# A change to a kernel

A Trainium2 kernel in raw Bass. Each change is traced through the code before it is run; then its result is given, and at the end why.

## The inputs

From the reference program:

~~~python
kernel_name = 'mk_xattn_ffn_d4_seqx_r8_a8e6a6'
~~~

The reference program's inputs, by name, type and shape:

~~~text
x: float32 [4, 512, 128]
ctx_1024: float32 [4, 77, 128]
mask_1xSxS2_ff0: float32 [1, 512, 77]
mask_BxSxS2_bk0: bool [4, 512, 77]
L0_xattn_fm_w: float32 [8, 8]
L0_xattn_fm_b: float32 [8]
L0_xattn_fc_w: float32 [128, 256]
L0_xattn_fc_b: float32 [128]
L0_ffn_Wg: float32 [128, 8]
L0_ffn_Ws1: float32 [128, 256]
L0_ffn_Ws3: float32 [128, 256]
L0_ffn_Ws2: float32 [256, 128]
L0_ffn_We1: float32 [8, 128, 256]
L0_ffn_We3: float32 [8, 128, 256]
L0_ffn_We2: float32 [8, 256, 128]
L1_xattn_Wq: float32 [128, 128]
L1_xattn_bq: float32 [128]
L1_xattn_Wk: float32 [128, 128]
L1_xattn_bk: float32 [128]
L1_xattn_Wv: float32 [128, 128]
L1_xattn_bv: float32 [128]
L1_xattn_Wo: float32 [128, 128]
L1_xattn_bo: float32 [128]
L1_ffn_gate_w: float32 [8, 128]
L1_ffn_gate_b: float32 [8]
L1_ffn_w1: float32 [8, 128, 512]
L1_ffn_b1: float32 [8, 512]
L1_ffn_w2: float32 [8, 512, 128]
L1_ffn_b2: float32 [8, 128]
L2_xattn_kernel_q: float32 [1, 1, 128, 128]
L2_xattn_kernel_k: float32 [1, 1, 128, 128]
L2_xattn_kernel_v: float32 [1, 1, 128, 128]
L2_xattn_bias_q: float32 [128]
L2_xattn_bias_k: float32 [128]
L2_xattn_bias_v: float32 [128]
L2_ffn_W1: float32 [512, 128]
L2_ffn_b1: float32 [512]
L2_ffn_W2: float32 [128, 512]
L2_ffn_b2: float32 [128]
L2_ffn_scale: float32 []
L3_xattn_Wq: float32 [128, 128]
L3_xattn_Wkv: float32 [128, 256]
L3_xattn_Wproj: float32 [128, 128]
L3_xattn_bproj: float32 [128]
L3_ffn_ln1_g: float32 [128]
L3_ffn_ln1_b: float32 [128]
L3_ffn_ln2_g: float32 [128]
L3_ffn_ln2_b: float32 [128]
L3_ffn_wq: float32 [128, 128]
L3_ffn_bq: float32 [128]
L3_ffn_wk: float32 [128, 128]
L3_ffn_bk: float32 [128]
L3_ffn_wv: float32 [128, 128]
L3_ffn_bv: float32 [128]
L3_ffn_wo: float32 [128, 128]
L3_ffn_bo: float32 [128]
L3_ffn_gate_w: float32 [128, 8]
L3_ffn_gate_b: float32 [8]
L3_ffn_w1: float32 [8, 128, 512]
L3_ffn_b1: float32 [8, 512]
L3_ffn_w2: float32 [8, 512, 128]
L3_ffn_b2: float32 [8, 128]
~~~

## The kernel

This version passes the check below. Parts that the changes do not touch are left out, as marked.

~~~python
from contextlib import ExitStack
from itertools import islice
import numpy as np
import concourse.bass as bass
from concourse import mybir
F32 = mybir.dt.float32
F32R = mybir.dt.float32r
BF16 = mybir.dt.bfloat16
U8 = mybir.dt.uint8
I32 = mybir.dt.int32
ALU = mybir.AluOpType
ACT = mybir.ActivationFunctionType
AX = mybir.AxisListType.X
NB, S, D, NK, NH = 4, 512, 128, 77, 16
NKP = NK + 1
# ... lines 16 to 36 left out
    def at(self, *key):
        return self.sem, self.place[key] if Signal.sure else 0
    def all(self):
        return self.sem, self.total
# ... lines 41 to 45 left out
    def wait_ge(self, sem, value):
        if value and self.met.get(sem.name, 0) < value:
            self.met[sem.name] = value
            self.e.wait_ge(sem, value)
# ... lines 50 to 63 left out
    def only(self, places, paired=False):
# ... lines 65 to 87 left out
def weave(*streams):
    def time(k):
        s, n = streams[k], at[k]
        if isinstance(s[1], list):
            return s[1][min(n, len(s[1]) - 1)]
        return n / s[1] + (s[2] if len(s) > 2 else 0)
    at, live = [0] * len(streams), set(range(len(streams)))
    while live:
        k = min(live, key=lambda i: (time(i), i))
        try:
            next(streams[k][0])
            at[k] += 1
        except StopIteration:
            live.remove(k)
# ... lines 102 to 115 left out
def program(nc, A, out):
    with ExitStack() as ctx:
# ... lines 118 to 123 left out
        def mm(e, o, l, r, first=True, last=True):
            return e.matmul(o, l, r, start=first, stop=last, skip_group_check=True)
# ... lines 126 to 134 left out
        KB = sb("KB", 3 * 2048, F32R)
# ... lines 136 to 142 left out
        VB = sb("VB", 2 * 1028)
# ... lines 144 to 152 left out
        ones = sb("ones", 128)
        msk = sb("msk", 48)
# ... lines 155 to 165 left out
        negI = sb("negI", 4 * NK + 4, BF16)
# ... lines 167 to 188 left out
        KNv = [[KN[:, 0:512], KN[:, 512:1024]], [KB[:, 3072:3584], KB[:, 3584:4096]]]
        QS = [QB[:, 512 * n:512 * n + 512] for n in range(3)]
        KS = [[KB[:, 1024 * n + 512 * m:1024 * n + 512 * m + 512] for m in range(2)] for n in range(3)]
        MXs = [KB[:, 4096 + 16 * n:4112 + 16 * n] for n in range(2)]
        MTs = [KB[:, 4608 + 128 * n:4736 + 128 * n] for n in range(2)]
# ... lines 194 to 197 left out
        MTc = [KB[:, 2464 + 512 * n:2976 + 512 * n] for n in range(2)]
        MXc = [KB[:, 3488 + 512 * n:4000 + 512 * n].rearrange("p (t c) -> p t c", t=4) for n in range(2)]
# ... lines 200 to 203 left out
        SEL = KB[:, 4512:5024].rearrange("p (r k) -> p r k", r=4)
        EK = [CX[:, 9120 + CK * n:9120 + CK * n + CK].rearrange("p (b k) -> p b k", b=4) for n in range(2)]
        vall = VB[:, 0:2048].rearrange("p (b h c) -> p b h c", b=4, h=16)
# ... lines 207 to 214 left out
        bv0 = OC[0:NK, 0:256]
# ... lines 216 to 228 left out
        rowf3 = [VB[:, 0:1028], VB[:, 1028:2056], RB[:, 6144:7172]]
# ... lines 230 to 273 left out
        class Att:
            def __init__(self, vd, scale, wq, wk, wv, wo, bq, bk, bv, n0, ready, expo=False, mask=False):
                self.vd, self.scale, self.nq = vd, scale, vd // 8
                self.wq, self.wk, self.wv, self.wo, self.bq, self.bk, self.bv = wq, wk, wv, wo, bq, bk, bv
                self.n0, self.ready, self.expo, self.mask = n0, ready, expo, mask
                self.rows = [msk[:, 36 + r % 2:37 + r % 2] if expo else msk[:, 32 + r:33 + r] for r in range(4)]
# ... lines 280 to 284 left out
        a0 = Att(16, 1.0 / float(np.sqrt(np.float32(128))), two(wv0), two(wv0), wvp, two(S0[:, 1024:1280]),
                 cols[:, 0:1], cols[:, 0:1], bv0, 0, "l0", expo=True)
        a1 = Att(8, r8, one(w1v[:, 0:128]), one(w1v[:, 128:256]), w1v[:, 256:384], one(w1v[:, 384:512]),
                 cols[:, 2:3], cols[:, 6:7], bias[0:NK, 640:768], 1, "l1")
        a3 = Att(8, float(8 ** -0.5), one(w3[:, 0:128]), one(w3[:, 128:256]), w3[:, 256:384], one(w3[:, 384:512]),
                 None, None, None, 2, "l3x", mask=True)
        class Self:
            vd, scale, ready = 8, r8, "l3s"
# ... lines 293 to 296 left out
        att = {"l0x": a0, "l1x": a1, "l3x": a3}
# ... lines 298 to 307 left out
        ld = {n: signal("ld_" + n, 16) for n in
              ("l0", "l0b", "ctx", "c", "x0", "x1", "x2", "x3", "c2", "rb", "cb", "l0f", "l1", "l2", "zero", "zero3",
               "l1f", "l2w", "l3x", "l3f", "l1b", "l3s", "zc", "l2m", "c3", "c0", "zero0")}
# ... lines 311 to 340 left out
        init, lnd, normed, qsplit, ksplit, kcD = signal("init"), signal("lnd"), signal("normed"), signal("qsplit"), signal("ksplit"), signal("kcD")
# ... lines 342 to 347 left out
        pinit, rstd, xrow = signal("pinit"), signal("rstd"), signal("xrow")
# ... lines 349 to 387 left out
        before = {2: 0, 3: 1, 8: 2, 9: 3, 10: 8, 11: 9, 20: 10, 21: 11, 22: 20, 23: 21}
        def mx_free(key):
            return mxT.at(before[key[0]]) if key[0] in before else init.at("mxc")
# ... lines 391 to 411 left out
        def tensor(e, w):
# ... lines 413 to 425 left out
            def norm(i):
                return none()
            def prepare(a):
                w.wait_ge(*ld[a.ready].all())
                w.wait_ge(*ld["ctx"].all())
                if a.expo:
                    w.wait_ge(*init.at("blk"))
                for c in range(a.nq):
                    k, free = banks.take(kact, a.n0, c)
                    w.wait_ge(*free)
                    mm(e, PS[:, k, 0:CK], a.wk[:, c, :], CT[:, :]).then_inc(*kproj(a.n0, c))
                    banks.hold(k)
                    yield
                    banks.free(k)
                yield
                n = NH * a.vd
                if a.expo:
                    w.wait_ge(*init.at("wvp"))
                for b in range(NB):
                    k, free = banks.take(vprep, a.ready, b)
                    w.wait_ge(*free)
                    mm(e, PS[0:NK, k, 0:n], CT[:, NKP * b:NKP * b + NK], a.wv).then_inc(*vproj(a.ready, b))
                    banks.hold(k)
                    yield
                    banks.free(k)
            def front(i):
# ... lines 452 to 455 left out
                elif kind == "l2f":
# ... lines 457 to 502 left out
            def back(i):
# ... lines 504 to 506 left out
                elif kind == "l2f":
# ... lines 508 to 510 left out
            def values(i, r):
# ... lines 512 to 514 left out
                w.wait_ge(*pinit.at("pt"))
# ... lines 516 to 523 left out
            def cross_back(i):
# ... lines 525 to 527 left out
                w.wait_ge(*init.at("sel"))
                for r in range(4):
                    M = NK if (b, r) == (3, 3) else 128
# ... lines 531 to 534 left out
                    for j in range(4):
                        w.wait_ge(*banks.take_at(4 + j, expd, i, r, j))
                        if not a.mask:
                            mm(e, PS[0:M, 4 + j, :], a.kmw[32 * j:32 * j + 32, 308 * b + NK * r:308 * b + NK * r + M], Q[32 * j:32 * j + 32, r * a.nq // 4, :], True, False)
# ... lines 539 to 541 left out
                    for j in range(4):
                        m = mm(e, PS[0:M, 4 + j, :], SEL[32 * j:32 * j + 32, r, 0:M], MTc[i % 2][32 * j:32 * j + 32, :], False, not a.mask)
# ... lines 544 to 553 left out
            def finish(a, key, fixed):
                nc2 = NH * a.vd // 128
# ... lines 556 to 586 left out
            def gate(b):
# ... lines 588 to 603 left out
                w.wait_ge(*pinit.at("ones"))
                R = rt[:, 512 * (i % 2):512 * (i % 2) + 448]
                mm(e, PS[:, k, 0:32], tri[:, :], R[:, 280:312], True, False)
                mm(e, PS[:, k, 0:32], ones[:, :], P0[b // 2][:, 32 * (b % 2):32 * (b % 2) + 32], False, True).then_inc(*logit(i, "rank"))
# ... lines 608 to 632 left out
            def place0(g):
# ... lines 634 to 636 left out
                mm(e, PS[:, k, 0:8], ones[:, :], P0[g][:, 64:72]).then_inc(*e0("count", g))
# ... lines 638 to 687 left out
            def route(b):
# ... lines 689 to 707 left out
                w.wait_ge(*pinit.at("ones"))
                R = rt[:, 512 * (b % 2):512 * (b % 2) + 512]
                mm(e, PS[:, k, 0:32], tri[:, :], R[:, 120:152], True, False)
                mm(e, PS[:, k, 0:32], ones[:, :], prev[:, 32 * b:32 * b + 32], False, True).then_inc(*logit("r", b, "rank"))
# ... lines 712 to 748 left out
            def l2_prepare():
# ... lines 750 to 755 left out
                for b in range(NB):
                    m = mm(e, PS[0:NK, k, 128 * b:128 * b + 128], CT[:, NKP * b:NKP * b + NK], S2v[:, 256:384])
# ... lines 758 to 765 left out
            def l2x_back(i):
# ... lines 767 to 771 left out
                mm(e, PS[0:NK, k, :], KP[:, NKP * b:NKP * b + NK], QP[:, 512 * (i % 2):512 * (i % 2) + 512]).then_inc(*pe2(i, "s"))
# ... lines 773 to 778 left out
                for t in range(4):
                    m = mm(e, PS[:, k, 128 * t:128 * t + 128], P[0:NK, 128 * t:128 * t + 128], VP[0:NK, 128 * b:128 * b + 128])
# ... lines 781 to 853 left out
            def first(s):
# ... lines 855 to 905 left out
            def route3(b):
# ... lines 907 to 932 left out
                mm(e, PS[:, k, 0:32], ones[:, :], P3[b // 3][:, 32 * (b % 3):32 * (b % 3) + 32], False, True).then_inc(*e3("rank", b))
# ... lines 934 to 955 left out
            def place3(g):
# ... lines 957 to 959 left out
                mm(e, PS[:, k, 0:8], ones[:, :], P3[g][:, 32 * len(BG[g]):32 * len(BG[g]) + 8]).then_inc(*e3("count", g))
# ... lines 961 to 999 left out
            def hook(name, places=()):
                if name == "banks":
                    banks.only(places)
                elif name == "self":
                    banks.only(range(7), True)
                elif name == "experts3":
                    banks.only(range(8))
            order(norm, ahead, front, back, tail, prepare, route, capacity, l2_prepare, self_norms, first, second, maxima, third, fourth, tail4,
                  route3, place3, experts3, gate, shared, place0, experts0, gather0, hook)
        def scalar(e, w):
# ... lines 1010 to 1015 left out
            def norm(i):
                return none()
            def prepare(a):
                for c in range(a.nq):
                    yield
                    P = PS[:, banks.of(kact, a.n0, c), 0:CK].rearrange("p (b k) -> p b k", b=4)
                    w.wait_ge(*kproj.at(a.n0, c))
                    if a.n0:
                        w.wait_ge(*kcA.at(a.n0 - 1, 0))
                        w.wait_ge(*kcD.at(a.n0 - 1, 0))
                    if a.expo:
                        w.wait_ge(*init.at("bq"))
                        e.activation(EK[c], P, ACT.Exp, bias=a.bk, scale=1.0).then_inc(*kact(a.n0, c))
                    elif a.bk is None:
                        e.activation(EK[c], P, ACT.Copy).then_inc(*kact(a.n0, c))
                    else:
                        w.wait_ge(*ld["cb"].all())
                        e.activation(EK[c], P, ACT.Identity, bias=a.bk, scale=1.0).then_inc(*kact(a.n0, c))
                    w.wait_ge(*kact.at(a.n0, c))
                    w.wait_ge(*ld["c"].all())
                    if a.n0 == 2:
                        w.wait_ge(*scored.at(3, 3, 3))
                    for r in range(1, 4 // a.nq, 2):
                        r += c * 4 // a.nq
                        m = e.activation(a.km[:, :, r, :], EK[c][:, :, 0:NK], ACT.Copy, scale=a.rows[r])
                    m.then_inc(*kcA(a.n0, c))
                yield
                for b in range(NB):
                    yield
                    if a.expo:
                        n = NH * a.vd
                        w.wait_ge(*vprep.at(a.ready, b))
                        E = slot[8 + b % 2]
                        e.activation(vall[0:NK, b, :, 0:a.vd], E[0:NK, 0:n].rearrange("p (h c) -> p h c", c=a.vd), ACT.Exp).then_inc(*vact(b))
            def front(i):
# ... lines 1051 to 1059 left out
                elif kind == "l2f":
# ... lines 1061 to 1063 left out
            def ahead(i):
# ... lines 1065 to 1070 left out
                for c in range(a.nq):
# ... lines 1072 to 1074 left out
                    if a.expo:
                        w.wait_ge(*init.at("bq"))
                        e.activation(Q[:, c, :], P, ACT.Exp, bias=a.bq, scale=1.0).then_inc(*qact(i, c))
                    elif a.bq is None:
# ... lines 1079 to 1095 left out
            def back(i):
                kind, b = units[i]
                if kind == "l2x":
# ... lines 1099 to 1102 left out
                    e.activation(slot[s][0:NK, :], PS[0:NK, banks.of(act2, i, "s"), :], ACT.Relu, bias=0.0,
                                 scale=1.0 / float(np.sqrt(np.float32(128)))).then_inc(*act2(i, "s"))
                    yield from idle(2)
                elif kind == "l2f":
# ... lines 1107 to 1116 left out
            def cross_back(i):
                a = att[units[i][0]]
                for r in range(4):
                    for j in range(4):
                        s, free = aslots.take(weighed, i, r, j)
                        w.wait_ge(*free)
                        w.wait_ge(*pinit.at("pt"))
                        w.wait_ge(*scored.at(i, r, j))
                        e.activation(slot[s][0:NK, :], PS[0:NK, 4 + j, :], ACT.Exp, bias=0.0, scale=a.scale).then_inc(*expd(i, r, j))
# ... lines 1126 to 1128 left out
            def finish(a, key):
                nc2 = NH * a.vd // 128
# ... lines 1131 to 1227 left out
            def self_norms(b):
# ... lines 1229 to 1235 left out
                for n, (N, bias_) in enumerate(((QN[b % 2], a4.bq), (KNv[b % 2], a4.bk))):
# ... lines 1237 to 1239 left out
                    elif b == 1:
                        w.wait_ge(*finT.at(23, 3))
                        w.wait_ge(*scored.at(23, 3, 3))
                    elif b >= 2:
# ... lines 1244 to 1246 left out
            def first(s):
# ... lines 1248 to 1311 left out
            order(norm, ahead, front, back, tail, prepare, route, capacity, l2_prepare, self_norms, first, second, maxima, third, fourth, tail4,
                  route3, place3, experts3, gate, shared, place0, experts0, gather0, lambda *a: None)
        def vector(e, w):
            def layernorm(src, dst, par, key, ready, free, step=128):
                s6 = st[:, 24 * par:24 * par + 24]
                s2 = mv[:, 8 * par:8 * par + 8].rearrange("p (t c) -> p t c", t=4)
                var, inv = ve[:, 8 * par:8 * par + 4], ve[:, 8 * par + 4:8 * par + 8]
                w.wait_ge(*ready)
                for t in range(4):
                    m = e.bn_stats(s6[:, 6 * t:6 * t + 6], src[:, 128 * t:128 * t + 128])
                m.then_inc(*lnd(*key, "s"))
                yield
                w.wait_ge(*lnd.at(*key, "s"))
                for t in range(4):
                    m = e.bn_aggr(s2[:, t, :], s6[:, 6 * t:6 * t + 6])
                m.then_inc(*lnd(*key, "a"))
                w.wait_ge(*lnd.at(*key, "a"))
                e.tensor_scalar(var, s2[:, :, 1], EPS, None, ALU.add).then_inc(*lnd(*key, "v"))
                yield from idle(2)
                w.wait_ge(*rstd.at(*key))
                w.wait_ge(*free)
                for t in range(4):
                    m = e.tensor_scalar(dst[:, step * t:step * t + 128], src[:, 128 * t:128 * t + 128], s2[:, t, 0:1], inv[:, t:t + 1],
                                        ALU.subtract, ALU.mult)
                m.then_inc(*normed(*key))
                yield
            def norm(i):
                kind, b = units[i]
                if i >= 18 and i < 20:
                    w.wait_ge(*lq[i % 2].at(i - 2))
                if i >= 20 and i < 22:
                    w.wait_ge(*lq[i % 2].at(i - 2))
                yield from layernorm(Xb[b], H0[b] if kind == "l0f" else Hv[i % 2], i % 2, (i,), x_at(i), own_free(i))
            def prepare(a):
                for c in range(a.nq):
                    yield
                    w.wait_ge(*kact.at(a.n0, c))
                    w.wait_ge(*ld["c"].all())
                    if a.n0 == 2:
                        w.wait_ge(*scored.at(3, 3, 3))
                    for r in range(0, 4 // a.nq, 2):
                        r += c * 4 // a.nq
                        m = e.tensor_scalar(a.km[:, :, r, :], EK[c][:, :, 0:NK], a.rows[r], None, ALU.mult)
                    m.then_inc(*kcD(a.n0, c))
                yield
                vd, n = a.vd, NH * a.vd
# ... lines 1358 to 1365 stand in the diff
                    k = banks.of(vprep, a.ready, b)
                    src = PS[0:NK, k, 0:n].rearrange("p (h c) -> p h c", c=vd)
                    dst = vall[0:NK, b, :, 0:vd]
                    if a.expo:
                        if b >= 2:
                            w.wait_ge(*vact.at(b - 2))
                        w.wait_ge(*init.at("bv"))
                        m = e.tensor_tensor(slot[8 + b % 2][0:NK, 0:n], PS[0:NK, k, 0:n], a.bv, ALU.add)
                    elif a.bv is None:
                        m = e.tensor_copy(dst, src)
                    else:
                        w.wait_ge(*ld["rb"].all())
                        m = e.tensor_tensor(dst, src, a.bv.rearrange("p (h c) -> p h c", c=vd), ALU.add)
                    m.then_inc(*vprep(a.ready, b))
            def front(i):
                kind, b = units[i]
                if kind not in att:
                    yield from idle(2)
                if kind == "l2x":
                    yield
                elif kind == "l2f":
                    par = i % 2
                    yield from idle(3)
                    w.wait_ge(*pe2.at(i, "w1"))
                    if i >= 18:
                        w.wait_ge(*pe2.at(i - 2, "down"))
                    w.wait_ge(*capD.at(7))
                    w.wait_ge(*ld["cb"].all())
                    w.wait_ge(*ld["l2w"].all())
                    e.scalar_tensor_tensor(W1x[:, 512 * par:512 * par + 512], PS[:, banks.of(dve2, i, "w1"), :], cols[:, 12:13],
                                           S2v[:, 384:896], ALU.mult, ALU.add).then_inc(*dve2(i, "w1"))
                    yield
                    w.wait_ge(*pe2.at(i, "w2"))
                    e.scalar_tensor_tensor(W2x[:, 512 * par:512 * par + 512], PS[:, banks.of(dve2, i, "w2"), :], cols[:, 12:13],
                                           S2v[:, 896:1408], ALU.mult, ALU.add).then_inc(*dve2(i, "w2"))
                else:
                    yield from cross_front(i)
            def ahead(i):
                yield from idle(att[units[i][0]].nq + 1)
            def cross_front(i):
                kind, b = units[i]
# ... lines 1407 to 1411 left out
                for t in range(4):
                    w.wait_ge(*raw.at(i, t))
                    o = M[:, t, :].rearrange("p (i c) -> p i c", i=4)[:, :, 0:4]
                    e.tensor_reduce(o, PS[:, 0:4, 0:308].rearrange("p i (r k) -> p i r k", k=NK), AX, ALU.max).then_inc(*rmax(i, t))
# ... lines 1416 to 1420 left out
                    e.tensor_scalar(m4, m4.bitcast(F32), 0.0, None, ALU.max).then_inc(*rmax(i, "all"))
# ... lines 1422 to 1429 left out
            def back(i):
                kind, b = units[i]
                if kind == "l2x":
# ... lines 1433 to 1436 left out
                    e.tensor_tensor(P[0:NK, :], P[0:NK, :], mkf[0:NK, :], ALU.add).then_inc(*dve2(i, "s"))
# ... lines 1438 to 1440 left out
                elif kind == "l2f":
# ... lines 1442 to 1461 left out
            def finish(a, key, par, dst, row, x1=None):
                vd, nc2 = a.vd, NH * a.vd // 128
                for j in range(4):
# ... lines 1465 to 1467 left out
                    if x1 is not None:
                        w.wait_ge(*xone.at(*key))
                        e.tensor_tensor(R, O[:, :, vd], x1[:, j, :], ALU.add).then_inc(*den_(*key, j, "d"))
                        w.wait_ge(*den_.at(*key, j, "d"))
                        e.reciprocal(R, R).then_inc(*den_(*key, j))
                    else:
                        e.reciprocal(R, O[:, :, vd]).then_inc(*den_(*key, j))
# ... lines 1475 to 1477 left out
                    e.tensor_tensor(ON[:, 256 * j:256 * j + NH * vd].rearrange("p (h c) -> p h c", c=vd), O[:, :, 0:vd],
                                    R.rearrange("p (h o) -> p h o", o=1).broadcast_to((128, NH, vd)), ALU.mult).then_inc(*onorm(*key, j))
# ... lines 1480 to 1495 left out
            def picked(key, L, R, n):
# ... lines 1497 to 1506 left out
                e.tensor_tensor(r, r, v4(rev[:, :]), ALU.mult).then_inc(*route_(*key, n + 2))
# ... lines 1508 to 1514 left out
            def gate(b):
# ... lines 1516 to 1529 left out
                e.scalar_tensor_tensor(L2, oh1, -BIG, L, ALU.mult, ALU.add).then_inc(*route_(i, 7))
# ... lines 1531 to 1534 left out
                w.wait_ge(*init.at("p0"))
# ... lines 1536 to 1553 left out
                e.tensor_scalar(T[:, 0:4], T[:, 0:4], 3.0, None, ALU.mult).then_inc(*route_(i, 19))
# ... lines 1555 to 1557 left out
                e.tensor_tensor(w0[b].rearrange("p (a t) -> p a t", a=2), gv.rearrange("p (a t) -> p a t", a=2),
                                T[:, 4:8].rearrange("p (o t) -> p o t", o=1).broadcast_to((128, 2, 4)), ALU.mult).then_inc(*route_(i, "w"))
                yield
            def shared(b):
                i = 4 + b
                for c in range(2):
# ... lines 1564 to 1566 left out
                    e.tensor_tensor(P, P, PS[:, banks.of(glu, i, c), :], ALU.mult).then_inc(*glu(i, c))
# ... lines 1568 to 1570 left out
                e.scalar_tensor_tensor(Xb[b], PS[:, banks.of(mixed, i), :], 1.0 / 3.0, Xb[b], ALU.mult, ALU.add).then_inc(*mixed(i))
            def place0(g):
# ... lines 1573 to 1586 left out
                e.tensor_tensor(v8(cmp_), wide(nt), v8(c_low), ALU.mult).then_inc(*route_(*key, 3))
# ... lines 1588 to 1590 left out
                e.tensor_scalar(b128, base, 128.0, -1.0, ALU.mult, ALU.add).then_inc(*route_(*key, 5))
                yield
                for b in (2 * g, 2 * g + 1):
# ... lines 1594 to 1600 left out
                    e.tensor_tensor(P, picks, C.rearrange("p (o x) -> p o x", o=1).broadcast_to((128, 2, 32)), ALU.mult).then_inc(*route_(*key, 7, b))
# ... lines 1602 to 1615 left out
            def experts0():
                def turn0(q):
                    yield
                def up(i):
                    w.wait_ge(*a0e.at("s", i))
                    P = hid0[i % 3]
                    e.tensor_tensor(P, P, PS[:, banks.of(d0e, "h", i), 256:512], ALU.mult).then_inc(*d0e("h", i))
# ... lines 1623 to 1638 left out
            def gather0(b):
# ... lines 1640 to 1643 left out
                for n in range(2):
                    if n:
                        w.wait_ge(*comb.at("one", b))
                    for t in range(4):
                        x = Xb[b][:, 128 * t:128 * t + 128]
                        m = e.scalar_tensor_tensor(x, G0[b][n][:, 128 * t:128 * t + 128], w0[b][:, 4 * n + t:4 * n + t + 1], x, ALU.mult, ALU.add)
                    m.then_inc(*(comb(b) if n else comb("one", b)))
                yield
            def route(b):
# ... lines 1653 to 1684 left out
                w.wait_ge(*pinit.at("prev"))
# ... lines 1686 to 1697 left out
                e.tensor_scalar(C2, psl2, CAP + 0.5, 10000.0, ALU.is_gt, ALU.mult).then_inc(*route_(*key, 10))
# ... lines 1699 to 1701 left out
                e.tensor_tensor(C, C, oh1, ALU.mult).then_inc(*route_(*key, 12))
# ... lines 1703 to 1709 left out
            def capacity():
# ... lines 1711 to 1724 left out
                def down(x):
# ... lines 1726 to 1735 left out
                    for n, (_, c) in enumerate(CP):
                        e.scalar_tensor_tensor(o[0:c, n, 128:256], o[0:c, n, 0:128], o[0:c, n, 256:257], o[0:c, n, 128:256],
                                               ALU.mult, ALU.add).then_inc(*capV("r", x, n))
# ... lines 1739 to 1747 left out
            def l2_prepare():
# ... lines 1749 to 1751 left out
                vb = bias[0:NK, 768:896].rearrange("p (o d) -> p o d", o=1).broadcast_to((NK, 4, 128))
                e.tensor_tensor(VP[0:NK, :].rearrange("p (b d) -> p b d", b=4), PS[0:NK, banks.of(dve2, "v"), :].rearrange("p (b d) -> p b d", b=4),
                                vb, ALU.add).then_inc(*dve2("v"))
                w.wait_ge(*dve2.at("v"))
                e.tensor_scalar(VP[0:NK, :], VP[0:NK, :], 0.0, None, ALU.max).then_inc(*dve2("v"))
                yield
            def self_norms(b):
# ... lines 1759 to 1766 left out
                w.wait_ge(*(weighed.at("s", 4 * b - 5, 3) if b >= 2 else init.at("v4")))
# ... lines 1768 to 1777 left out
            def first(s):
# ... lines 1779 to 1796 left out
            def route3(b):
# ... lines 1798 to 1812 left out
                w.wait_ge(*init.at("p3"))
# ... lines 1814 to 1828 left out
            def place3(g):
# ... lines 1830 to 1846 left out
                e.tensor_tensor(v8(low), wide(nt), v8(c_low), ALU.mult).then_inc(*route_(*key, 3))
# ... lines 1848 to 1851 left out
                e.tensor_scalar(b128, base, 128.0, -1.0, ALU.mult, ALU.add).then_inc(*route_(*key, 5))
                yield
                for b in BG[g]:
# ... lines 1855 to 1860 left out
                    e.tensor_tensor(C, C, oh, ALU.mult).then_inc(*route_(*key, 7, b))
# ... lines 1862 to 1881 left out
                w.wait_ge(*route_.at(*key, 12))
                e.tensor_tensor(Q.rearrange("p (i c e) -> p i c e", c=4, e=8),
                                T.rearrange("p (i o e) -> p i o e", o=1, e=8).broadcast_to((128, n, 4, 8)),
                                b1t[:, 32:64].rearrange("p (o e c) -> p o c e", o=1, c=4).broadcast_to((128, n, 4, 8)), ALU.mult).then_inc(*route_(*key, 13))
                yield
                w.wait_ge(*route_.at(*key, 13))
                e.tensor_reduce(BS[g], Q.rearrange("p (i e) -> p i e", e=8), AX, ALU.add).then_inc(*route_(*key, "bias"))
                yield
            def experts3():
                def turn3(q):
                    yield
                    n = quads3[q][2]
                    w.wait_ge(*q3x[q % 4].at(q))
                    e.tensor_scalar(to3[:, 4 * q:4 * q + n], raws3[q % 4][:, 0:n, 256], 4096.0, None, ALU.add).then_inc(*d3e("to", q))
                    w.wait_ge(*d3e.at("to", q))
                    e.tensor_copy(ints[:, 4 * q:4 * q + n], to3[:, 4 * q:4 * q + n])
                def up(i):
                    if i % 2 == 0:
                        g = quads3[tiles3[i][0]][0]
                        w.wait_ge(*e3.at("u", i))
                        w.wait_ge(*p3_free("d", i))
                        w.wait_ge(*route_.at("p3", g, "bias"))
                        k = banks.of(d3e, "u", i)
                        for c in range(4):
                            m = e.tensor_scalar(slot[3 + i % 3][:, 128 * c:128 * c + 128], PS[:, k, 128 * c:128 * c + 128],
                                                CT[:, 4 * i + c:4 * i + c + 1], 0.0, ALU.add, ALU.max)
                        m.then_inc(*d3e("u", i))
                    yield
                def down(i):
                    yield
                    q, t = tiles3[i]
                    s = slice(128 * t, 128 * t + 128)
                    w.wait_ge(*e3.at("d", i))
                    w.wait_ge(*o3_free(q))
                    e.tensor_tensor(slot[6 + q % 2][:, s], PS[:, banks.of(resid, "out", i), 0:128], raws3[q % 4][:, t, 128:256], ALU.add).then_inc(*resid("out", i))
                    if t == quads3[q][2] - 1:
                        resid.also("o", q)
                yield from steps3(up, turn3, down)
            def hook(name, *a):
                if name == "masks":
                    w.wait_ge(*ld["l2"].all())
                    w.wait_ge(*pinit.at("mkb"))
# ... lines 1924 to 1929 stand in the diff
                        vz = v.rearrange("p (g c) -> p g c", c=32)
                        e.memset(vz[:, :, 9:32], 0.0)
                        m = e.memset(vz[:, :, 8:9], 1.0)
                    m.then_inc(*init("v4"))
                elif name == "self":
                    w.wait_ge(*vproj.at("l3x", 3))
                    e.memset(P3[0][:, 0:8], 0.0)
                    e.memset(P3[1][:, 0:8], 0.0).then_inc(*init("p3"))
# ... lines 1938 to 1943 stand in the diff
            blk = S0[:, 768:1024].rearrange("p (a e) -> p a e", e=8)
            e.tensor_tensor(blk, blk, F8, ALU.mult).then_inc(*init("blk"))
            w.wait_ge(*init.at("blk"))
            w.wait_ge(*ld["l0b"].all())
            e.tensor_tensor(cols[:, 0:1], cols[:, 0:1], cols[:, 1:2], ALU.mult).then_inc(*init("bq"))
            for c in range(2):
                m = e.tensor_copy(wvp[:, 128 * c:128 * c + 128].rearrange("p (j i e) -> p j i e", j=2, i=4),
# ... lines 1951 to 1962 stand in the diff
            def layernorm(par, key):
                yield
                w.wait_ge(*lnd.at(*key, "v"))
                w.wait_ge(*pinit.at("half"))
                e.tensor_tensor(ve[:, 8 * par + 4:8 * par + 8], ve[:, 8 * par:8 * par + 4], nh[:, :], ALU.pow).then_inc(*rstd(*key))
                yield from idle(3)
            def add_row(x, row, key):
                r = bias[:, 128 * row:128 * row + 128].rearrange("p (o d) -> p o d", o=1).broadcast_to((128, 4, 128))
                v = x.rearrange("p (t d) -> p t d", t=4)
                w.wait_ge(*ld["rb"].all())
                w.wait_ge(*normed.at(*key))
                e.tensor_tensor(v, v, r, ALU.add).then_inc(*xrow(*(key if key[0] != "s" else ("y", key[1]))))
            def norm(i):
                kind, b = units[i]
                yield from layernorm(i % 2, (i,))
                if kind in rows:
                    add_row(Xb[b], rows[kind], (i,))
            def ahead(i):
                kind, b = units[i]
                yield
                yield
                if not att[kind].mask:
                    return
                Q = queries_at(i)[:, 0, :]
                w.wait_ge(*qact.at(i, 0))
                w.wait_ge(*(qw1[(i - 1) % 2].at(i - 1, 2) if i > 20 else (None, 0)))
                e.tensor_copy(QHL[0], Q).then_inc(*split("qhi", i))
                w.wait_ge(*split.at("qhi", i))
                e.tensor_tensor(QHL[1], Q, QHL[0].bitcast(F32), ALU.subtract).then_inc(*split("qlo", i))
            def prepare(a):
                if not a.mask:
                    return
                yield
                yield
                w.wait_ge(*kact.at(a.n0, 0))
                e.tensor_copy(KHL[0], CX[:, 9120:9120 + CK]).then_inc(*split("khi", a.n0))
                w.wait_ge(*split.at("khi", a.n0))
                e.tensor_tensor(KHL[1], CX[:, 9120:9120 + CK], KHL[0].bitcast(F32), ALU.subtract).then_inc(*split("klo", a.n0))
                yield
            def route(b):
                yield from layernorm(2, ("r", b))
                r = row1[b % 2]
# ... lines 2005 to 2086 left out
            def hook(name, *a):
                if name == "self":
                    w.wait_ge(*scored.at(23, 3, 3))
                    for n in range(3):
                        e.memset(KB[:, 1024 * n:1024 * n + 1024].bitcast(F32), 0.0).then_inc(*pinit("ks", n))
            nothing = lambda *a: none()
            e.memset(nh[:, :], -0.5).then_inc(*pinit("half"))
            e.memset(ones[:, :], 1.0).then_inc(*pinit("ones"))
            e.memset(prev[:, 0:8], 0.0).then_inc(*pinit("prev"))
            e.memset(PT[:, 0:4096], 0.0).then_inc(*pinit("pt"))
            e.memset(negI[:, :], 0.0)
            e.memset(mkb[:, :], 0.0).then_inc(*pinit("mkb"))
            order(norm, ahead, nothing, nothing, nothing, prepare, route, capacity, nothing, self_norms, nothing, nothing, nothing, nothing, nothing, tail4,
                  route3, place3, experts3, nothing, nothing, place0, nothing, gather0, hook)
        def sync(e, w):
            def load(name, dst, src):
                e.dma_start(dst, src).then_inc(*ld[name]())
            def front(i):
# ... lines 2105 to 2113 left out
                elif kind == "l2x":
                    yield
                elif kind == "l3x":
# ... lines 2117 to 2159 left out
            def first(s):
# ... lines 2161 to 2166 left out
                w.wait_ge(*pinit.at("ks", s % 3))
# ... lines 2168 to 2267 left out
            def hook(name, *a):
                if name == "l0f0":
                    w.wait_ge(*vproj.at("l0", 3))
                    load("l2w", S2[:, :], A["l2_w"])
                elif name == "l1x0":
                    for q in q0in:
                        w.wait_ge(*q.all())
                    w.wait_ge(*e0.at("d", 2 * NT0 - 1))
                    load("l1f", w1e, A["l1_w1"].rearrange("e p n -> p e n"))
                    w.wait_ge(*route_.at("p0", 1, "te"))
                    load("l3x", w3[:, 0:512], A["l3x_w"])
                    for b in range(NB):
                        w.wait_ge(*comb.at(b))
                    load("l1f", w2e, A["l1_w2"].rearrange("e (c p) n -> p e c n", p=128))
                elif name == "l1x":
                    w.wait_ge(*outp.at(11))
                    load("l1b", b2r, A["l1_b2r"])
                elif name == "capacity":
                    for q in eo:
                        w.wait_ge(*q.all())
                    for b in range(NB):
                        e.dma_start(Xb[b].rearrange("p (t d) -> p t d", t=4), x1[S * b:S * b + S, :].rearrange("(t p) d -> p t d", p=128)).then_inc(*xl[b](b))
                    load("l3s", w4[:, 0:512], A["l3s_w"])
                elif name == "l2m":
                    w.wait_ge(*capD.at(7))
                    load("l2m", mkf[0:NK, :], A["mfT"])
                    keys(2)
                elif name == "l3x1":
                    w.wait_ge(*dve2.at(19, "w2"))
                    load("c3", C3[:, 0:128], A["c_3"])
                    for b in range(NB):
                        for n in range(2):
                            load("zc", zqk[n][b].rearrange("(a r) c -> a r c", r=32)[:, 24:32, :], A["c_z"][n])
# ... lines 2301 to 2305 left out
            load("c", msk[:, :], A["c_mask"])
            x_in(0)
            load("c", ident[:, :], A["c_ident"])
            load("l0b", OC[0:NK, 0:512], A["fm_br"])
# ... lines 2310 to 2320 left out
            load("l2", mk8[0:NK, :], A["mbT"])
# ... lines 2322 to 2325 left out
            w.wait_ge(*init.at("ot"))
# ... lines 2327 to 2339 left out
            order(nothing, ahead, front, nothing, nothing, nothing, route, capacity, nothing, self_norms, first, nothing, maxima, nothing, nothing,
                  nothing, nothing, nothing, experts3, nothing, nothing, nothing, experts0, nothing, hook)
# ... lines 2342 to 2372 left out
                if i == NT[0]:
                    yield from down(i - 2)
                    yield from down(i - 1)
                    yield from turn3(Q3[0])
                if i < N3:
                    yield from up(i)
                    q, t = tiles3[i]
                    if t == 1 and q + 1 not in (Q3[0], len(quads3)):
                        yield from turn3(q + 1)
                if i >= 2 and i not in (NT[0], NT[0] + 1):
                    yield from down(i - 2)
        def order(norm, ahead, front, back, tail, prepare, route, capacity, l2_prepare, self_norms, first, second, maxima, third, fourth, tail4,
                  route3, place3, experts3, gate, shared, place0, experts0, gather0, hook):
            FRONT = {"l2x": 3, "l2f": 6}
            BACK = {"l2x": 3, "l2f": 5}
            RING = {8: [4, 5], 9: [1], 12: range(8), 20: [4, 5, 6, 7], 21: [1]}
            def cross(i):
                return 0 <= i < 24 and units[i][0] in att
            def run(i, *more, norm_at=(0.1, 0.3, 0.32, 0.5, 0.55), ahead_at=(0.62, 0.82, 0.89)):
                if i in RING:
                    hook("banks", RING[i])
                first = i in (0, 8, 12, 20)
                streams = []
                if cross(i) and first:
                    streams.append((ahead(i), [0.0, 0.01, 0.02]))
                if i < 24:
                    streams.append((front(i), [0.03, 0.25, 0.5, 0.75, 0.95] if cross(i) else FRONT[units[i][0]]))
                if cross(i - 1) and i != 12:
                    streams.append((back(i - 1), [0.06, 0.31, 0.38, 0.56, 0.63, 0.81, 0.84]))
                elif i not in (0, 8, 12):
                    n = BACK[units[i - 1][0]]
                    streams.append((back(i - 1), 2 * n, 0.05) if i == 20 else (back(i - 1), [0.2, 0.45, 0.87, 1.2]) if n == 3 else (back(i - 1), n, 0.2))
                if cross(i - 2) and i not in (12, 13):
                    two = att[units[i - 2][0]].nq == 2
                    if 10 <= i <= 12:
                        at = [0.12, 0.15, 0.2, 0.32, 0.34, 0.4] + ([0.41, 0.46] if two else [0.46])
                    else:
                        at = [0.12, 0.4, 0.44, 0.66, 0.7, 0.86] + ([0.9, 0.97] if two else [0.97])
                    streams.append((tail(i - 2), at))
                if i < 23 and i != 11:
                    streams.append((norm(i + 1), list(norm_at)))
# ... lines 2414 to 2420 stand in the diff
                                                            0.29, 0.48, 0.52)]
            hook("banks", [1])
            weave((back(3), [0.06, 0.31, 0.38, 0.56, 0.63, 0.81, 0.88]), (tail(2), [0.12] + [0.4 + 0.07 * n for n in range(8)]),
                  (norm(5), [0.01, 0.06, 0.07, 0.2, 0.25]), (gate(0), gate_at(0.03, 0.9)), (gate(1), gate_at(0.51, 0.85)))
            hook("l0f0")
            hook("banks", [1, 4, 5, 6, 7])
            weave((place0(0), [0.0, 0.02, 0.06, 0.1, 0.12, 0.13, 0.2, 0.27, 0.34, 0.41, 0.48, 0.52, 0.54]),
                  (tail(3), [0.04 + 0.05 * n for n in range(9)]), (norm(6), [0.03, 0.06, 0.065, 0.18, 0.2]), (gate(2), gate_at(0.35)),
                  (shared(0), [0.05, 0.12, 0.22]), (shared(1), [0.28, 0.38, 0.6]), (norm(7), [0.52, 0.55, 0.56, 0.75, 0.78]))
            tiles = experts0()
            part = lambda a, b: (islice(tiles, place_at(b) - place_at(a) if b < 2 * NT0 else None), place_at(b) - place_at(a))
            hook("banks", range(6))
            weave(part(0, 23), (gate(3), gate_at(0.02, 0.3)), (shared(2), [0.25, 0.28, 0.36]), (shared(3), [0.6, 0.65, 0.75]),
                  (place0(1), [0.22, 0.24, 0.26, 0.28, 0.3] + [0.31 + 0.05 * n for n in range(8)]))
            second_rows = gather0(1)
            weave(part(23, 36), (gather0(0), [0.2, 0.25, 0.3, 0.35, 0.8]), (prepare(a1), 6),
                  (islice(second_rows, 4), [0.45, 0.5, 0.55, 0.9]), (norm(8), [0.81, 0.84, 0.85, 0.97, 0.98]))
            run(8, part(36, 46), (second_rows, [0.28, 0.3]), norm_at=(0.32, 0.37, 0.38, 0.56, 0.6))
            run(9, (gather0(2), [0.01, 0.02, 0.03, 0.04, 0.76]), (gather0(3), [0.06, 0.07, 0.86, 0.87, 0.99]),
                norm_at=(0.77, 0.78, 0.8, 0.89, 0.9), ahead_at=(0.96, 0.98))
            hook("l1x0")
            routes = [route(b) for b in range(3)]
            route_end = [0.04, 0.05, 0.08, 0.13, 0.14, 0.16, 0.205, 0.21, 0.22, 0.23]
            run(10, (islice(routes[0], 10), [0.51, 0.56, 0.61, 0.66, 0.71, 0.865, 0.9, 0.92, 0.94, 0.96]))
            run(11, (routes[0], route_end), (islice(routes[1], 10), [0.51, 0.56, 0.61, 0.66, 0.71, 0.82, 0.87, 0.9, 0.93, 0.96]))
            weave((back(11), [0.06, 0.31, 0.38, 0.56, 0.63, 0.81, 0.88]), (tail(10), [0.05 * n for n in range(9)]), (routes[1], route_end),
                  (routes[2], 20, 0.47), (tail(11), [0.92 + 0.02 * n for n in range(9)]), (route(3), 20, 1.05))
            hook("banks", range(8))
            hook("l1x")
            hook("masks")
            weave((prepare(a3), 6))
            weave((capacity(), 1))
            hook("capacity")
            hook("l2m")
            weave((l2_prepare(), 6))
            weave((norm(12), 6))
            for i in range(12, 24):
                run(i)
                hook({21: "l3x1"}.get(i, ""))
            weave((back(23), [0.06, 0.31, 0.38, 0.56, 0.63, 0.81, 0.88]), (tail(22), [0.05 * n for n in range(9)]), (self_norms(0), 20))
            hook("self")
            scores, values = {}, {}
            for i in range(19):
                b, g = i // 4, i % 4
                streams = []
                if i < 16:
                    streams.append((first(i), [0.4]))
# ... lines 2468 to 2502 left out
                weave(*streams)
            hook("experts3")
# ... lines 2505 to 2516 left out
            weave((experts3(), tile_at), (last_route(), route_at))
# ... lines 2518 to 2542 left out
def kernel(**inputs):
# ... lines 2544 to 2547 left out
    I = {k: _np.asarray(v) for k, v in inputs.items()}
    rows = lambda v: _np.broadcast_to(v.reshape(1, -1), (128, v.size))
    msk = _np.zeros((128, 48), _np.float32)
    part = _np.arange(128) % 32
    for n in range(4):
        msk[:, 32 + n], msk[:, 38 + n] = part // 8 == n, -1.0 * (part == n)
    for n in range(2):
        msk[:, 36 + n] = part // 16 == n
    for n in range(2):
        msk[:, 42 + n] = _np.arange(128) // 32 % 2 == n
        msk[:, 44 + n] = -1.0 * (part == 24) * msk[:, 42 + n]
# ... lines 2559 to 2568 left out
    C = {
        "x": I["x"], "ctxT": _np.pad(I["ctx_1024"].transpose(2, 0, 1), ((0, 0), (0, 0), (0, 1))).reshape(128, CK),
        "c_ident": _np.eye(128, dtype=_np.float32), "c_mask": msk,
        "l0_pack": _np.concatenate([_np.tile(I["L0_xattn_fm_w"].T, (16, 1)), block.reshape(128, 256),
                                    I["L0_xattn_fc_w"].T[place16].reshape(2, 128, 128).transpose(1, 0, 2).reshape(128, 256)], 1),
        "c_tri": _np.triu(_np.ones((128, 128), _np.float32)),
        "c_off": _np.concatenate([_np.tile(_np.arange(8) * CAP - 1.0, (128, 4)), _np.arange(2048).reshape(16, 128).T], 1).astype(_np.float32),
        "c_3": _np.concatenate([_np.tile(_np.concatenate([_np.arange(16) * 128, _np.tril(_np.ones((8, 8)), -1).ravel(),
                                                          _np.arange(24), _np.arange(8)]), (128, 1)),
                                _np.arange(2048).reshape(16, 128).T - 4096], 1).astype(_np.float32),
        "c_0": _np.tile(_np.concatenate([_np.tile(_np.arange(8) * 128, 8), _np.tril(_np.ones((8, 8)), -1).ravel(),
# ... lines 2580 to 2584 left out
        "fm_br": _np.concatenate([_np.tile(I["L0_xattn_fm_b"], (NK, 32)), _np.tile(sign[:256], (NK, 1))], 1),
# ... lines 2586 to 2604 left out
        "mfT": I["mask_1xSxS2_ff0"][0].T, "mbT": I["mask_BxSxS2_bk0"].transpose(2, 0, 1).reshape(NK, 2048),
# ... lines 2606 to 2620 left out
~~~

## The check

Each version is built for the chip and then run in the instruction-level simulator with its race detector on. The run must end, and the outputs must be finite and agree with the reference within bounds. A version can fail by a data race, a semaphore race, a deadlock, NaN or inf, wrong values, a read of memory that it has not written, or a refusal by the build. The simulator fills memory that was never written with NaN and refuses most reads of bytes that still belong to an earlier tile.

## Change 1, to the kernel above

~~~diff
--- before.py
+++ after.py
@@ -1358,8 +1358,8 @@
                 vz = VB[0:NK, 0:2048].rearrange("p (g c) -> p g c", c=32)
                 if not a.expo:
                     w.wait_ge(*weighed.at(11 if a.mask else 3, 3))
-                e.memset(vz[:, :, vd + 1:32], 0.0)
-                e.memset(vz[:, :, vd:vd + 1], 1.0)
+                    e.memset(vz[:, :, vd + 1:32], 0.0)
+                    e.memset(vz[:, :, vd:vd + 1], 1.0)
                 for b in range(NB):
                     yield
                     w.wait_ge(*vproj.at(a.ready, b))
@@ -1924,6 +1924,12 @@
                     e.tensor_copy(mkb[0:NK, :], mk8[0:NK, :])
                     i3 = ident[0:NK, 0:NK].rearrange("p (o k) -> p o k", o=1).broadcast_to((NK, 4, NK))
                     e.tensor_scalar(negI[0:NK, 0:4 * NK].rearrange("p (h k) -> p h k", h=4), i3, -BIG, None, ALU.mult).then_inc(*masks("l3x"))
+                elif name == "first":
+                    w.wait_ge(*pinit.at("ones"))
+                    w.wait_ge(*ld["c"].all())
+                    for r in range(4):
+                        m = e.tensor_scalar(SEL[:, r, :], ones[:, :], msk[:, 38 + r:39 + r], None, ALU.mult)
+                    m.then_inc(*init("sel"))
                 elif name == "l3x1":
                     w.wait_ge(*pe2.at(19, "down"))
                     for v in V4:
@@ -1938,6 +1944,10 @@
             e.memset(OT[:, :], 0.0).then_inc(*init("ot"))
             e.memset(P0[0][:, 0:8], 0.0)
             e.memset(P0[1][:, 0:8], 0.0).then_inc(*init("p0"))
+            e.memset(KB[:, 3488:4512].bitcast(F32), 0.0).then_inc(*init("mxc"))
+            vz = VB[0:NK, 0:2048].rearrange("p (g c) -> p g c", c=32)
+            e.memset(vz[:, :, a0.vd + 1:32], 0.0)
+            e.memset(vz[:, :, a0.vd:a0.vd + 1], 1.0)
             e.memset(VB[64:128, 0:2048], 0.0)
             w.wait_ge(*ld["l0"].all())
             F8 = S0[:, 760:768].rearrange("p (o e) -> p o e", o=1).broadcast_to((128, 32, 8))
@@ -1951,12 +1961,6 @@
                                   wv0[:, 128 * c:128 * c + 128].rearrange("p (i j e) -> p j i e", j=2, i=4))
             m.then_inc(*init("wvp"))
             e.tensor_tensor(bv0, bv0, OC[0:NK, 256:512], ALU.mult).then_inc(*init("bv"))
-            e.memset(KB[:, 3488:4512].bitcast(F32), 0.0).then_inc(*init("mxc"))
-            w.wait_ge(*pinit.at("ones"))
-            w.wait_ge(*ld["c"].all())
-            for r in range(4):
-                m = e.tensor_scalar(SEL[:, r, :], ones[:, :], msk[:, 38 + r:39 + r], None, ALU.mult)
-            m.then_inc(*init("sel"))
             order(norm, ahead, front, back, tail, prepare, route, capacity, l2_prepare, self_norms, first, second, maxima, third, fourth, tail4,
                   route3, place3, experts3, gate, shared, place0, experts0, gather0, hook)
         def gpsimd(e, w):
@@ -2414,7 +2418,8 @@
                     if cross(i + 1) and not i + 1 in (8, 20):
                         streams.append((ahead(i + 1), list(ahead_at)))
                 weave(*streams, *more)
-            weave((prepare(a0), 7), (norm(0), 5))
+            weave((prepare(a0), 7), (norm(0), 9))
+            hook("first")
             for i in range(4):
                 run(i)
             gate_at = lambda t, n=1.0: [t + n * x for x in (0.0, 0.04, 0.14, 0.17, 0.18, 0.19, 0.2, 0.21, 0.22, 0.23, 0.24, 0.25, 0.26, 0.27, 0.28,
~~~

### Trace

1. The diff, in order.
 - Vector `prepare`: the two `vz` memsets (columns `vd+1:32` and `vd`) move under `if not a.expo:`, so `prepare(a0)` no longer issues them. They touch VB partitions 0 to 76, columns 0 to 2047.
 - Vector `hook`: a new branch `"first"` waits on `pinit "ones"` and `ld["c"]`, writes the four SEL blocks (KB columns 4512:5024) and increments `init("sel")`.
 - Vector setup: the `mxc` memset of KB 3488:4512 moves up, and the `vz` memsets for `a0.vd` = 16 are added. All three stand before `e.memset(VB[64:128, 0:2048], 0.0)`.
 - Vector setup end: the old `mxc` and `sel` blocks with their two waits are removed.
 - Driver: `norm(0)` gets pace 9 instead of 5, and `hook("first")` runs before `run(0)`.

2. Names in the first hunk. `vz` is assigned in `prepare` above the `if`. For a1 and a3 the wait on `weighed.at(...)` is followed by both memsets, as before. For a0 (`expo=True`) neither memset runs. The a0 contents of the pad columns and of column 16 therefore rest on setup alone.

3. Does `hook("first")` reach every queue? Vector has the branch. Tensor's hook tests `banks`, `self` and `experts3`. Scalar's is `lambda *a: None`. Gpsimd tests `self`. The printed branches of sync hold no `first`. Only vector emits anything for it.

4. SEL: who reads it, and when? The tensor reads it in `cross_back` after `w.wait_ge(*init.at("sel"))`. The first such use is `back(0)` inside `run(1)`. Vector emits SEL before `run(0)`, and its waits need only gpsimd's ones memset and sync's startup loads `load("c", msk[:, :], ...)` and `load("c", ident[:, :], ...)`. None of these depends on `run(0)`, so no cycle forms. `SEL[:, r, :]` is 128 wide, as is `ones[:, :]`; the scalar is a `[128,1]` column of `msk`. The operands are those of the removed block.

5. Waits that leave setup: `pinit "ones"` and `ld["c"]`. Vector reads `msk` in `prepare(a0)` through `a.rows[r]`, and `w.wait_ge(*ld["c"].all())` is issued there. `ones` is next read by vector in the hook, behind its own wait. That removal is covered.

6. `mxc` moved up: KB 3488:4512 ends where SEL starts at 4512. MXc[0] is 3488:4000 and MXc[1] is 4000:4512, both inside it. `mx_free` uses `init.at("mxc")` by key, and `at` looks up the place of that key. A reordering of `mxc` among the increments of one engine shifts the numbers only. Whether each lookup follows the renumbering depends on Signal lines that are left out; `self.place[key]` suggests it does.

7. Pace 9 for `norm(0)`: vector `layernorm` waits on `rstd` from gpsimd, which waits on `lnd "v"` from vector and on `pinit "half"`. Gpsimd's `prepare(a0)` returns at once because `a.mask` is false. Vector's `prepare(a0)` waits on `kact`, `vproj` and `vact`, produced by tensor and scalar, whose `norm` is `none()`. Slower or faster interleaving adds no circular wait. The driver is shared by all queues.

8. Setup around VB, in issue order after the change:
 `vz = VB[0:NK, 0:2048].rearrange("p (g c) -> p g c", c=32)`
 `e.memset(vz[:, :, a0.vd + 1:32], 0.0)` writes partitions 0 to 76, columns 17 to 31 of each of 64 groups.
 `e.memset(vz[:, :, a0.vd:a0.vd + 1], 1.0)` writes partitions 0 to 76, column 16 of each group: columns 16, 48, 80, ... 2032.
 `e.memset(VB[64:128, 0:2048], 0.0)` writes partitions 64 to 127, every column.
 NK is 77, so the last memset overlaps the ones on partitions 64 to 76, which is 13 keys.

9. Which write stays? All three are on the Vector queue, which the Trainium skill's PSUM page describes as strict FIFO, and its VectorE page says the next op normally does not start until the pipe has emptied. The large memset is the later one, so column 16 of partitions 64 to 76 ends as 0.0. Could the race detector object to two adjacent overlapping writes on one engine without a wait? The printed code has no exact precedent with neighbouring instructions. The skill's warning about same-engine hazards is on read-after-write. This stays a minor possibility.

10. Is the 1.0 restored before layer 0 reads it? In `prepare(a0)`, vector writes `slot[8 + b % 2]` (expo branch), and scalar writes `vall[0:NK, b, :, 0:a.vd]` with `a.vd` = 16, columns 0 to 15. Column 16 is never named. Before the change, the `vz` memsets inside `prepare(a0)` came after the VB zeroing, so partitions 64 to 76 got 1.0 again. Now the next ones are those of `prepare(a1)`, after `weighed.at(3, 3)`, past all of layer 0's attention. For b = 0, 1, 2 and 3 alike, keys 64 to 76 have values but no one.

11. What reads column 16? In `finish`, `e.reciprocal(R, O[:, :, vd])` takes output column `vd` as the softmax denominator, and `O[:, :, 0:vd]` times R gives the head output. The `values` matmul lines are left out, but the denominator at column `vd` can come only from VB's column of ones. The numerator sums 77 keys and the denominator only 64, so the output is too large by about 77/64, roughly 1.2, and unevenly with the weights. The denominator remains positive and finite through the first 64 keys, so there is no inf.

12. Does a later step cancel that? The factor varies by row and head, and the attention output goes into the layer's residual stream and on to top-k routing at layer 0. A normalization does not remove a factor on one term of a sum. Expert picks can also change. The error should exceed a rounding bound by far.

13. Uninitialised bytes in VB: columns 17 to 31 of partitions 0 to 63 are zeroed by the first memset, and 64 to 127 by the last. Columns 0 to 15 on 0 to 63 come from scalar. Nothing in columns 0 to 2047 is left as NaN, and that question is settled by the coverage of the three memsets and scalar's writes.

14. Weighing. The SEL move, the pacing and the `mxc` move bring no fault. The certain fault is the order in setup: the zeroing of `VB[64:128]` follows the ones and erases 13 of the 77 denominators' entries for layer 0, on every schedule. The forecast is a run that ends with finite outputs that disagree with the reference. A complaint about the adjacent overlapping memsets is the lesser alternative.

Verdict before the run: it gives wrong values (chance of passing: 4 in 100).

### Result

The version failed with a data race.

~~~text
RaceCondition: Single-core race (core 0)
WRITE(VB) without proper synchronization with prior op WRITE(VB) which is DVE instruction #5, but this WRITE is only synchronized with DVE instructions through #0.
Prior Instruction I-3203 : DVE Memset out=[dt.float32@VB_set+17:[[2056, 77], [32, 64], [1, 15]]] mode=Const constant=0 
Current Instruction I-3205 : DVE Memset out=[dt.float32@VB_set+131584:[[2056, 64], [1, 2048]]] mode=Const constant=0 
~~~

## Trying a fix

The message names two DVE memsets. I-3203, instruction #5, zeroes VB partitions 0 to 76, columns 17 to 31 of each group; I-3205 starts at 131584 = 64 * 2056, so it is `e.memset(VB[64:128, 0:2048], 0.0)`. They share partitions 64 to 76, and no wait precedes the second, hence "through #0". Step 9 held this only a minor possibility. The added setup `vz` lines before the zeroing set it off, and it would also erase the ones there, as steps 8 to 10 say. A wait alone would leave those zeros. The repair needs zeroing first, then a completion wait, then `vz`. The `mxc` increment placed between them serves, with no new key, and keeps everything ahead of the `l0` wait.

~~~diff
--- before.py
+++ after.py
@@ -1945,9 +1945,10 @@
             e.memset(P0[0][:, 0:8], 0.0)
             e.memset(P0[1][:, 0:8], 0.0).then_inc(*init("p0"))
+            e.memset(VB[64:128, 0:2048], 0.0)
             e.memset(KB[:, 3488:4512].bitcast(F32), 0.0).then_inc(*init("mxc"))
+            w.wait_ge(*init.at("mxc"))
             vz = VB[0:NK, 0:2048].rearrange("p (g c) -> p g c", c=32)
             e.memset(vz[:, :, a0.vd + 1:32], 0.0)
             e.memset(vz[:, :, a0.vd:a0.vd + 1], 1.0)
-            e.memset(VB[64:128, 0:2048], 0.0)
             w.wait_ge(*ld["l0"].all())
             F8 = S0[:, 760:768].rearrange("p (o e) -> p o e", o=1).broadcast_to((128, 32, 8))
~~~

The wait on `mxc` covers the earlier VB zeroing in the same queue, as the wait on `blk` did before the change, and the ones now land last. The two `vz` writes are disjoint. Later increments of `vprep` follow them, so scalar and tensor stay ordered behind them. The number of `init` increments is unchanged. The remaining risk is a hidden fault in the moved SEL block or in left-out waits; it looks small. Chance of passing: 88 in 100.

The patched version passed the check.

The run confirms that the new order passes the detector and the value check; the patched version was not run on a chip. The patch cures both the race and the lost ones. The `vz` memsets now also wait for the `mxc` memset, which they do not touch. That tensor stays ordered behind `vprep` rests on left-out lines. No hunk was tested alone.

## Why change 1 failed

The rule that decides the case comes from the message: two DVE writes of the same bytes need a completion wait or an explicit drain between them, even on one engine.

Before the change, the zeroing preceded the `blk` multiply, and `w.wait_ge(*init.at("blk"))` stood between it and the `vz` memsets in `prepare(a0)`.

A chip would likely be harmed, though by the order rather than by the race (not run). By the Trainium skill's model in "VectorE: DVE Perf Modes", an output starting in another quadrant is held until earlier Vector instructions finish. The zeroing starts at partition 64 after outputs at partition 0, so it would land last. It would erase column 16 for 13 keys, which `e.reciprocal(R, O[:, :, vd])` needs in its denominator.

The trace in hindsight. Step 9 found the right kind of pair and dismissed it: "This stays a minor possibility." It assumed that queue order settles two overlapping writes for the detector. Strict FIFO gives issue order, and the skill page says that the drain is no data-visibility fence and that a next op that is not held starts earlier. The step did not work out whether this one is held.

Its remark that no neighbouring pair is an exact precedent holds for the printed lines: the two Vector instructions writing `VP[0:NK, :]` in `l2_prepare` have `w.wait_ge(*dve2.at("v"))` between them, but the second also reads what the first wrote. The nearer guide was the old code, where the same two overlapping writes had a completion wait between them. Step 5 listed only the waits that were removed with the SEL block. It missed that the memsets moved from after `w.wait_ge(*init.at("blk"))` to before the zeroing.

Step 14 put wrong values first, although the detector stops at the pair. The second fault, the ones lost on partitions 64 to 76, follows from the printed lines in steps 8 to 10; that layer 0 sums them into its denominator, in step 11, also rests on the left-out `values` matmul. The failing run did not reach it. The patched version does not have it, because its `vz` memsets come last.

To carry over. When a write moves within the Vector engine's queue, list every write it overlaps by partition and column, and check that a completion wait or an explicit drain still stands between each pair. Then check separately which value is written last.
